# A change to a kernel

A Trainium2 kernel in Tile. Each change is traced through the code before it is run; then its result is given, and at the end why.

## The inputs

From the reference program:

~~~python
kernel_name = 'mk_perceiver_d1_seqx_r2_7e8c6c'
~~~

The reference program's inputs, by name, type and shape:

~~~text
x: float32 [4, 128, 1024]
ctx_2048: float32 [4, 2048, 1024]
L0_xattn_Wq: float32 [1024, 1024]
L0_xattn_bq: float32 [1024]
L0_xattn_Wkv: float32 [1024, 2048]
L0_xattn_bkv: float32 [2048]
L0_xattn_Wp: float32 [1024, 1024]
L0_xattn_bp: float32 [1024]
L0_attn_Wq: float32 [1024, 1024]
L0_attn_bq: float32 [1024]
L0_attn_Wk: float32 [1024, 1024]
L0_attn_bk: float32 [1024]
L0_attn_Wv: float32 [1024, 1024]
L0_attn_bv: float32 [1024]
L0_attn_Wo: float32 [1024, 1024]
L0_attn_bo: float32 [1024]
L0_ffn_gate_up_packed: int32 [5632, 128]
L0_ffn_gate_up_scales: float16 [8, 5632]
L0_ffn_down_packed: int32 [1024, 352]
L0_ffn_down_scales: float16 [22, 1024]
~~~

## The kernel

This version passes the check below. Parts that the changes do not touch are left out, as marked.

~~~python
import math
from contextlib import ExitStack
import numpy as np
import concourse.bass as bass
import concourse.tile as tile
from concourse import bass_isa, mybir
from concourse._compat import with_exitstack
from concourse.bass import ts
from concourse.masks import make_causal_mask, make_identity
F32 = mybir.dt.float32
BF16 = mybir.dt.bfloat16
F16 = mybir.dt.float16
I32 = mybir.dt.int32
I16 = mybir.dt.int16
# ... lines 15 to 17 left out
AX = mybir.AxisListType
PSUM = bass.MemoryType.PSUM
DRAM = bass.MemoryType.DRAM
P = 128
B, S, C = 4, 128, 1024
NT = B * S // P
NC = C // P
H, D = 16, 64
NP = H // 2
NK = 4 * 2048
KB = NK // 512
KT = NK // P
KC = 2048
NKC = NK // KC
SC = 1024
NSC = NK // SC
# ... lines 34 to 37 left out
COPIES_DVE = (0, 4)
INNER = 2816
WORDS = INNER // 8
V_AUTO = KT - 4
TILE = 2 * NC
V_QUANT = (5, 54)
# ... lines 44 to 49 stand in the diff
FP4_UP = 16384.0
FP4_BITS = 0x8E000000 - (1 << 32)
# ... lines 52 to 78 left out
):
    nc = tc.nc
    const = ctx.enter_context(tc.tile_pool(name="const", bufs=1))
    dram = ctx.enter_context(tc.tile_pool(name="dram", bufs=1, space=DRAM))
    ident = const.tile([P, P], F32, name="ident")
    make_identity(nc, ident)
    k_d = [dram.tile([H, 2, D, KC // 2], BF16, name=f"k_d{c}") for c in range(NKC)]
    sk_d = [dram.tile([H, KC], F32, name=f"sk_d{c}") for c in range(NKC)]
    v_d = dram.tile([NK, C], F32, name="v_d")
    sv_d = dram.tile([1, C], F32, name="sv_d")
# ... lines 89 to 106 stand in the diff
            nc.vector.bn_stats(st[:, i, :], xt[:, ts(i, 512)])
        mv = pool.tile([P, 2], F32, name="ln_mv", tag="ln_mv", bufs=2)
        nc.vector.bn_aggr(mv, st)
        rstd = pool.tile([P, 1], F32, name="ln_rstd", tag="ln_rstd", bufs=2)
        nc.vector.tensor_scalar_add(rstd, mv[:, 1:2], 1e-5)
# ... lines 112 to 120 stand in the diff
    def split_hi(src, hi):
        nc.scalar.mul(hi, src, 1.0 - 0.5 / UP)
    def split_lo(src, hi, lo, df):
        nc.vector.tensor_tensor(lo, src, hi, ALU.subtract)
        nc.vector.scalar_tensor_tensor(df, lo, -1.0 - UP, src, ALU.mult, ALU.add)
    def matmul_halves(a, b, lhs, rhs):
        for k in range(NC):
            for i, ps in enumerate((a, a, b)):
                nc.tensor.matmul(
                    ps,
                    lhsT=lhs(i, k),
                    rhs=rhs(i, k),
                    start=(k == 0 and i != 1),
                    stop=(k == NC - 1 and i != 0),
                )
    def heads(t):
        return t.rearrange("p (h d) -> p h d", d=D)
    def quantise(pool, val, n, s_out, out_b, pre=1.0):
        am = pool.tile([P, n], F32, name="am", tag="am", bufs=2)
        nc.vector.tensor_reduce(am, heads(val), AX.X, ALU.max, apply_absolute_value=True)
        if pre != 1.0:
            nc.vector.tensor_scalar_mul(am, am, pre)
        nc.vector.tensor_scalar(s_out, am, 1.0 / 127.0, 1e-8, ALU.mult, ALU.max)
        rs = pool.tile([P, n], F32, name="rs", tag="rs", bufs=2)
        nc.vector.reciprocal(rs, s_out)
        if pre != 1.0:
            nc.vector.tensor_scalar_mul(rs, rs, pre)
        nc.vector.tensor_tensor(
            heads(out_b), heads(val), rs.unsqueeze(2).to_broadcast([P, n, D]), ALU.mult
        )
    xq = ExitStack()
    qpool = xq.enter_context(tc.tile_pool(name="qpool", bufs=1, side="right"))
# ... lines 153 to 237 stand in the diff
    def project(s, n, k):
        if k == 0:
            accs[s, n] = [kv_ps.tile([P, 512], F32, name=f"kv_{c}", tag="ps") for c in "ab"]
        a, b = accs[s, n]
        for i, ps in enumerate((a, a, b)):
            nc.tensor.matmul(
                ps,
                lhsT=tokens[s][i][:, k, :],
                rhs=w3[s < KT][k][i][:, ts(n, 512)],
                start=(k == 0 and i != 1),
                stop=(k == NC - 1 and i != 0),
# ... lines 249 to 255 stand in the diff
        nc.vector.scalar_tensor_tensor(f, b, -1.0 / UP, f, ALU.mult, ALU.add)
# ... lines 257 to 271 stand in the diff
        for g in range(8):
            nc.sync.dma_start(
                out=scales[ts(g, 16), :],
                in_=g_src[g0 + g % (n // 16), cols].partition_broadcast(16),
# ... lines 276 to 289 stand in the diff
            scales.unsqueeze(1).to_broadcast([P, len(by), n]),
            ALU.mult,
        )
        nc.gpsimd.dma_start(out=dst, in_=w.rearrange("p (i n) -> p i n", n=n))
    def ffn_weights():
# ... lines 295 to 300 left out
        for n in range(2):
# ... lines 302 to 307 left out
            for q in range(REST):
                w0 = P * WHOLE + 32 * q
                words, scales = load_words(
                    dn_packed, slice(w0, w0 + 32), cols, dn_scales, 8 * WHOLE + 2 * q
# ... lines 312 to 369 stand in the diff
            nc.gpsimd.dma_start(
                out=vq_d[:, :, v - 1 : v + 1, :].rearrange("p n i d -> n p (i d)"),
                in_=vq.rearrange("n p i d -> n p (i d)"),
            )
# ... lines 374 to 390 stand in the diff
        )
        if u % 2 == 1:
            c, at_tile = divmod(u, KC // P)
            group, block = divmod(at_tile // 2, SC // 256)
            half, at_block = divmod(block, SC // 512)
            at_key = 512 * group + 256 * at_block
            hs = H // 2 * n
            for j in range(2):
                nc.gpsimd.dma_start(
                    out=k_d[c][
                        hs + j : hs + H // 2 : 2, half, :, at_key : at_key + 256
                    ].rearrange("p d n -> d p n"),
# ... lines 403 to 409 stand in the diff
            nc.scalar.copy(row[:, :, e], pt)
# ... lines 411 to 419 stand in the diff
            for k in range(NC):
                for n in range(2):
                    do(TILE * (KT - 2) + 4 * k + 2 * (s - KT + 2) + n, project, s, n, k)
        else:
            for n in range(2):
# ... lines 425 to 432 stand in the diff
        do(at + lo + 1, load_tokens, s + 2)
    for s in range(V_AUTO, KT - 2):
        e = TILE * (s + 1)
        do(e - 7.8, join, s, 0)
        do(e + 0.2, join, s, 1)
        do(e + 2.2, keep_v, s)
# ... lines 439 to 448 stand in the diff
    do(at + 6.6, join, KT - 2, 1)
    for n in range(2):
        do(at + 6.7, join, KT - 1, n)
# ... lines 452 to 458 left out
        at = TILE * (KT + u)
# ... lines 460 to 474 left out
    at = TILE * (KT + 2)
# ... lines 476 to 481 left out
    for u in range(first, last):
        at = TILE * (KT + u)
        upto = -(-KT * (u + 1 - first) // (last - first))
        for i, v in enumerate(range(done, upto)):
# ... lines 486 to 494 stand in the diff
    opool = opool_s.enter_context(tc.tile_pool(name="opool", bufs=1))
# ... lines 496 to 524 stand in the diff
            h, t = units[n]
            if g == 0:
                mx = small.tile([P, NSC], F32, name="mx", tag="mx")
# ... lines 528 to 540 left out
                )
# ... lines 542 to 548 stand in the diff
                op1=ALU.max,
                accum_out=state[n]["mx"][:, g : g + 1],
# ... lines 551 to 586 left out
        def values(n, g):
# ... lines 588 to 604 left out
            if t == NT - 1:
# ... lines 606 to 609 left out
                nc.vector.scalar_tensor_tensor(
# ... lines 611 to 614 left out
                    ALU.mult,
                    ALU.mult,
                )
# ... lines 618 to 628 stand in the diff
        with tc.manual_schedule():
            for s in range(n_steps + LAG_V):
                n, g = divmod(s, NSC)
# ... lines 632 to 650 left out
    xpool = ctx.enter_context(tc.tile_pool(name="xpool", bufs=1, side="right"))
    x1 = xpool.tile([P, NT, C], F32, name="x1")
    sa_s = ExitStack()
# ... lines 654 to 667 stand in the diff
    PART = NT * GROUP
    w_src2 = [w.rearrange("(k p) n -> p k n", p=P)[:, :, ts(n, 512)] for w, n in PARTS]
    w_first = {}
    w3s = {}
    acc = {}
# ... lines 673 to 680 left out
    def load_bias(b, n):
        row = sa.tile([P, 512], F32, name="row", tag="row", bufs=3)
        nc.sync.dma_start(out=row, in_=b[ts(n, 512)].partition_broadcast(P))
# ... lines 684 to 690 stand in the diff
            pool.tile([P, 2, 512], F32R, name=f"sw_{c}", tag=f"sw_{c}")
# ... lines 692 to 694 left out
    def split_pair(h, kp):
# ... lines 696 to 698 left out
    def first_transposes(t):
        xoT = sa.tile([P, NC, P], F32, name="xoT", tag="sc", bufs=3)
        for g in range(2):
            pt = sa_ps.tile([P, 4, P], F32, name="pt", tag="pt", bufs=3)
            for i in range(4):
                nc.tensor.transpose(pt[:, i, :], xo[g][:, t, ts(i, P)], ident)
            nc.scalar.copy(xoT[:, ts(g, 4), :], pt)
        live["xoT", t] = xoT
    def first_split(t):
# ... lines 708 to 720 stand in the diff
        nc.tensor.matmul(
            acc[0, t],
# ... lines 723 to 730 left out
                sa_ps.tile([P, 512], F32, name=f"acc_{c}", tag=c) for c in "ab"
            ]
        w3 = w3s[h, k // 2]
        a, b = acc[h, t]
        for i, ps in enumerate((a, a, b)):
# ... lines 736 to 742 left out
    def join(h, t, plus, dst):
        a, b = acc.pop((h, t))
        nc.vector.scalar_tensor_tensor(dst, a, 1.0 + 1.0 / UP, plus, ALU.mult, ALU.add)
        nc.vector.scalar_tensor_tensor(dst, b, -1.0 / UP, dst, ALU.mult, ALU.add)
# ... lines 747 to 758 left out
    def normalise(t, up=1.0):
# ... lines 760 to 763 left out
        nc.scalar.activation(rstd, rstd, AF.Sqrt)
        nc.vector.reciprocal(rstd, rstd)
        xn = live["xn", t] = sa.tile([P, C], F32, name="xn", tag="sc", bufs=3)
# ... lines 767 to 779 stand in the diff
        f = live["f", h, t] = sa.tile([P, 512], F32, name="f", tag="f", bufs=1)
        join(h, t, row[0], f)
# ... lines 782 to 798 left out
        pt = sa_ps.tile([P, 4, P], F32, name="pt", tag="pt", bufs=3)
# ... lines 800 to 834 left out
        pt = sa_ps.tile([P, 4, P], F32, name="pt", tag="pt", bufs=3)
# ... lines 836 to 839 left out
    def causal_values(t, n, q):
# ... lines 841 to 851 left out
        if q == 1:
            sm = live.pop(("sm", t, n))
            nc.vector.reciprocal(sm, sm)
# ... lines 855 to 862 stand in the diff
    cs = sa.tile([P, 2, D], F32, name="cs")
    mask = sa.tile([P, P], BF16, name="mask")
    rows = {}
    def keep(key, fn, *args):
        rows[key] = fn(*args)
    with tc.manual_schedule():
# ... lines 869 to 878 left out
        for h, (w, n) in enumerate(PARTS):
# ... lines 880 to 898 left out
            for t in range(NT):
# ... lines 900 to 908 left out
                elif h == 1:
# ... lines 910 to 917 stand in the diff
                    do(e + 0.2, lambda *a: join_rotary(*a, [rows[a[0]]]), h, t)
                    do(e + 6.5, rotary_transposes, h, t, "qT", 4)
                elif h in (4, 6):
# ... lines 921 to 927 left out
                    if n == 1 and t == 0:
                        do(v, half_tile, aos, "ao", n, "x0")
                    for q in range(2):
# ... lines 931 to 945 stand in the diff
    opool_s.close()
    with tc.tile_pool(name="ff_t", bufs=2) as ff_t, tc.tile_pool(name="ff", bufs=1) as ff:
        hT = [ff.tile([P, 512], F32, name=f"hT{j}", tag=f"hT{j}") for j in range(NI)]
        ss = ff.tile([P, NT, 2], F32, name="ss")
        def load_ffn(src, n):
            raw = ff_t.tile([P, C], F32, name="fw_raw", tag="fw_raw")
            nc.sync.dma_start(out=raw.rearrange("p (i n) -> p i n", n=n), in_=src)
# ... lines 953 to 1031 stand in the diff
    thetas = np.repeat(np.power(np.float32(10000.0), exps), 2)
    angles = pos * thetas[None, :]
# ... lines 1034 to 1055 left out
def kernel(**inputs):
# ... lines 1057 to 1073 left out
    args = [
        nc.dram_tensor(k, v.shape, mybir.dt.from_np(v.dtype), kind="ExternalInput").ap()
# ... lines 1076 to 1082 left out
~~~

## The check

Each version is built for the chip and then run in the instruction-level simulator with its race detector on. The run must end, and the outputs must be finite and agree with the reference within bounds. A version can fail by a data race, a semaphore race, a deadlock, NaN or inf, wrong values, a read of memory that it has not written, or a refusal by the build. The simulator fills memory that was never written with NaN and refuses most reads of bytes that still belong to an earlier tile. Tile gives a tile its slot at its first write; tiles of one tag take their slots in the order in which the code first writes them, while other ready work may be reordered; a deadlock over slots is found when the kernel is built.

## Change 1, to the kernel above

~~~diff
--- before.py
+++ after.py
@@ -44,6 +44,7 @@
 NI = INNER // P
 WHOLE = 2
 REST = (NI - 8 * WHOLE) // 2
+EARLY = 8
 LOWEST = -3.0e38
 F16_UNITS = 16777216.0
 UP = 4096.0
@@ -89,18 +90,6 @@
     vq_d = dram.tile([NP, P, KT, P], F16, name="vq_d")
     gu_d = dram.tile([2 * NI, P, NC, P], F32, name="gu_d")
     dn_d = dram.tile([2, NI // 2, P, 2, 512], F32, name="dn_d")
-    def load_row(pool, row, n, name):
-        t = pool.tile([P, n], F32, name=name)
-        nc.sync.dma_start(out=t, in_=row.partition_broadcast(P))
-        return t
-    def transpose_into(psum, dst, src, columns, scale=1.0):
-        for g in range(2):
-            pt = psum.tile([P, 4, P], F32, name="pt", tag="pt", bufs=2)
-            for i in range(4):
-                nc.tensor.transpose(pt[:, i, :], columns(src, 4 * g + i), ident)
-            nc.scalar.mul(dst[:, 4 * g : 4 * g + 4, :], pt, scale)
-    def chunk(src, k):
-        return src[:, ts(k, P)]
     def layernorm(pool, xt, xn):
         st = pool.tile([P, 2, nc.vector.BN_STATS_DIM], F32, name="ln_st", tag="ln_st", bufs=2)
         for i in range(2):
@@ -112,9 +101,6 @@
         nc.scalar.activation(rstd, rstd, AF.Sqrt)
         nc.vector.reciprocal(rstd, rstd)
         nc.vector.tensor_scalar(xn, xt, mv[:, 0:1], rstd, ALU.subtract, ALU.mult)
-    def matmul_chunks(ps, lhs, rhs):
-        for k in range(NC):
-            nc.tensor.matmul(ps, lhsT=lhs(k), rhs=rhs(k), start=(k == 0), stop=(k == NC - 1))
     def split(src, hi, lo, df):
         split_hi(src, hi)
         split_lo(src, hi, lo, df)
@@ -153,85 +139,104 @@
     qT = qpool.tile([P, H, NT * P], BF16, name="qT")
     sq = qpool.tile([P, NT, H], F32, name="sq")
     nsq = qpool.tile([P, NT, H], F32, name="nsq")
+    early_s = ExitStack()
+    early = early_s.enter_context(tc.tile_pool(name="kv_early", bufs=2, side="right"))
+    q_s = ExitStack()
+    q_t = q_s.enter_context(tc.tile_pool(name="q_t", bufs=2, side="right"))
     kvstack = ExitStack()
     kv_w = kvstack.enter_context(tc.tile_pool(name="kv_w", bufs=1))
-    ident_b = kv_w.tile([P, P], BF16, name="ident_b")
-    make_identity(nc, ident_b)
-    vmax = kv_w.tile([P, C], F32, name="vmax", tag="vmax")
-    nc.vector.memset(vmax, 0.0)
+    kv_ps = kvstack.enter_context(tc.tile_pool(name="kv_ps", bufs=8, space=PSUM))
+    pools = {}
+    vmax = early.tile([P, C], F32, name="vmax", tag="vmax", bufs=1)
     w_src = xWkv.rearrange("(k p) n -> p k n", p=P)
-    def load_chunk(i, k, pool=kv_w, tag="w_raw"):
-        raw = pool.tile([P, C], F32, name="w_raw", tag=tag, bufs=2)
-        nc.sync.dma_start(out=raw, in_=w_src[:, k, ts(i, C)])
-        return raw
-    def halves_of_chunk():
-        return [kv_w.tile([P, C], F32R, name=f"w_{n}", tag=f"w_{n}", bufs=NC) for n in "hld"]
+    w3 = {0: [], 1: []}
+    bias = {0: [], 1: []}
+    agenda = []
+    def do(step, fn, *args):
+        agenda.append((step, len(agenda), fn, args))
+    def perform():
+        for step, _, fn, args in sorted(agenda, key=lambda a: a[:2]):
+            fn(*args)
+        agenda.clear()
+    raws, tokens, accs, fs = {}, {}, {}, {}
+    def weight_raw(i, k):
+        pool, tag = (pools["v"], "bits") if i == 0 and k % 2 else (early, "w_raw")
+        raws["w", i, k] = pool.tile([P, C], F32, name="w_raw", tag=tag, bufs=2)
+        nc.sync.dma_start(out=raws["w", i, k], in_=w_src[:, k, ts(i, C)])
+    def weight_hi(i, k):
+        w3[i].append(
+            [kv_w.tile([P, C], F32R, name=f"w_{n}", tag=f"w_{n}", bufs=NC) for n in "hld"]
+        )
+        split_hi(raws["w", i, k], w3[i][k][0])
+    def weight_lo(i, k):
+        split_lo(raws.pop(("w", i, k)), *w3[i][k])
+    def weight_up(i, k):
+        nc.scalar.mul(w3[i][k][1], w3[i][k][1], UP)
     def kv_bias(i, n):
         row = kv_w.tile([P, 512], F32, name="bkv", tag="bkv", bufs=3)
         nc.sync.dma_start(out=row, in_=xbkv[ts(2 * i + n, 512)].partition_broadcast(P))
         bias[i].append(row)
-    with tc.tile_pool(name="q_w", bufs=1) as q_w, tc.tile_pool(
-        name="q_ps", bufs=2, space=PSUM
-    ) as q_ps:
-        xts = []
-        for t in range(NT):
-            xt = q_w.tile([P, C], F32, name=f"xt{t}", tag="xt", bufs=2)
-            nc.sync.dma_start(out=xt, in_=x[ts(t, P), :])
-            xts.append(xt)
-        wq_src = xWq.rearrange("(k p) n -> p k n", p=P)
-        wqs = {}
-        for n in range(2):
-            for k in range(NC):
-                wqs[n, k] = q_w.tile([P, 512], F32, name=f"wq{n}_{k}", tag="wq", bufs=NC + 1)
-                nc.sync.dma_start(out=wqs[n, k], in_=wq_src[:, k, ts(n, 512)])
-        bq = load_row(q_w, xbq, C, "bq")
-        w3 = {0: [], 1: []}
-        bias = {0: [], 1: []}
-        for k in range(NC):
-            raw = load_chunk(1, k)
-            w3[1].append(halves_of_chunk())
-            split(raw, *w3[1][k])
-            nc.scalar.mul(w3[1][k][1], w3[1][k][1], UP)
-        for n in range(2):
-            kv_bias(1, n)
-        xnTs = []
-        for t in range(NT):
-            xn = q_w.tile([P, C], F32, name=f"xn{t}", tag="xn", bufs=1)
-            layernorm(q_w, xts[t], xn)
-            xnT = q_w.tile([P, NC, P], F32, name=f"xnT{t}")
-            transpose_into(q_ps, xnT, xn, chunk)
-            xnTs.append(xnT)
-        for n in range(2):
-            for t in range(NT):
-                ps = q_ps.tile([P, 512], F32, name="q_ps_t", tag="ps")
-                matmul_chunks(ps, lambda k: xnTs[t][:, k, :], lambda k: wqs[n, k])
-                qf = q_w.tile([P, 512], F32, name="qf", tag="qf", bufs=2)
-                nc.vector.tensor_tensor(qf, ps, bq[:, ts(n, 512)], ALU.add)
-                qn = q_w.tile([P, 512], I16, name="qn", tag="qn", bufs=2)
-                quantise(q_w, qf, 8, sq[:, t, ts(n, 8)], qn, pre=1.0 / math.sqrt(D))
-                qi = q_w.tile([P, 512], BF16, name="qi", tag="qi", bufs=2)
-                nc.scalar.copy(qi, qn)
-                pt = q_ps.tile([P, 4, P], BF16, name="q_pt", tag="ptb")
-                for p in range(4):
-                    nc.tensor.transpose(pt[:, p, :], qi[:, ts(p, P)], ident_b)
-                for j in range(2):
-                    rows = slice(D * j, D * j + D)
-                    nc.scalar.copy(qT[rows, 8 * n + j : 8 * n + 8 : 2, ts(t, P)], pt[rows])
+    q_w_s = ExitStack()
+    q_w = q_w_s.enter_context(tc.tile_pool(name="q_w", bufs=1))
+    wq_src = xWq.rearrange("(k p) n -> p k n", p=P)
+    xts, xns, xnTs, qps, qns, wqs, bqs, xpts = {}, {}, {}, {}, {}, {}, {}, {}
+    def load_x_of_q(t):
+        xts[t] = early.tile([P, C], F32, name=f"xt{t}", tag="c_raw")
+        nc.sync.dma_start(out=xts[t], in_=x[ts(t, P), :])
+    def load_wq(n, k):
+        wqs[n, k] = q_w.tile([P, 512], F32, name=f"wq{n}_{k}", tag="wq", bufs=NC + 1)
+        nc.sync.dma_start(out=wqs[n, k], in_=wq_src[:, k, ts(n, 512)])
+    def load_bq():
+        bqs[0] = early.tile([P, C], F32, name="bq", tag="c_l2", bufs=1)
+        nc.sync.dma_start(out=bqs[0], in_=xbq.partition_broadcast(P))
+    def norm_of_x(t):
+        xns[t] = early.tile([P, C], F32, name=f"xn{t}", tag="c_h2", bufs=1)
+        layernorm(q_t, xts.pop(t), xns[t])
+    def transposes_of_x(t):
+        xn = xns.pop(t)
+        xpts[t] = []
+        for g in range(2):
+            pt = kv_ps.tile([P, 4, P], F32, name="pt", tag="ps")
+            for i in range(4):
+                nc.tensor.transpose(pt[:, i, :], xn[:, ts(4 * g + i, P)], ident)
+            xpts[t].append(pt)
+    def copies_of_x(t):
+        xnTs[t] = q_w.tile([P, NC, P], F32, name=f"xnT{t}")
+        for g, pt in enumerate(xpts.pop(t)):
+            nc.scalar.copy(xnTs[t][:, ts(g, 4), :], pt)
+    def project_q(n, t, k):
+        if k == 0:
+            qps[n, t] = kv_ps.tile([P, 512], F32, name="q_ps", tag="ps")
+        nc.tensor.matmul(
+            qps[n, t], lhsT=xnTs[t][:, k, :], rhs=wqs[n, k], start=(k == 0), stop=(k == NC - 1)
+        )
+    def quantise_q(n, t):
+        qf = q_t.tile([P, 512], F32, name="qf", tag="qf")
+        nc.vector.tensor_tensor(qf, qps.pop((n, t)), bqs[0][:, ts(n, 512)], ALU.add)
+        qns[n, t] = q_t.tile([P, 512], I16, name="qn", tag="qn")
+        quantise(q_t, qf, 8, sq[:, t, ts(n, 8)], qns[n, t], pre=1.0 / math.sqrt(D))
+    def transpose_q(n, t):
+        qns[n, t, "T"] = q_t.tile([P, NP // 2, P], I16, name="qnT", tag="qnT")
+        nc.sync.dma_start_transpose(out=qns[n, t, "T"], in_=qns.pop((n, t)))
+    def store_q(n, t):
+        qnT = qns.pop((n, t, "T"))
+        for j in range(2):
+            rows = slice(D * j, D * j + D)
+            nc.scalar.copy(qT[rows, 8 * n + j : 8 * n + 8 : 2, ts(t, P)], qnT[rows])
+    def double_q():
         nc.vector.tensor_scalar_mul(nsq, sq, -1.0)
         nc.scalar.dma_start(out=qT[D:P, 0:H:2, :], in_=qT[0:D, 0:H:2, :])
         nc.scalar.dma_start(out=qT[0:D, 1:H:2, :], in_=qT[D:P, 1:H:2, :])
-    kv_c = kvstack.enter_context(tc.tile_pool(name="kv_c", bufs=3))
-    kv_t = kvstack.enter_context(tc.tile_pool(name="kv_t", bufs=2))
-    kv_only = ExitStack()
-    kv_v = kv_only.enter_context(tc.tile_pool(name="kv_v", bufs=2))
-    kv_ps = kvstack.enter_context(tc.tile_pool(name="kv_ps", bufs=8, space=PSUM))
     raws, tokens, accs, fs = {}, {}, {}, {}
     def load_tokens(s):
         if s < 2 * KT:
-            raws[s] = kv_c.tile([P, NC, P], F32, name="c_raw", tag="c_raw", bufs=2)
+            raws[s] = early.tile([P, NC, P], F32, name="c_raw", tag="c_raw")
             nc.sync.dma_start(out=raws[s], in_=ctxT[s % KT])
     def tokens_hi(s):
-        tokens[s] = [kv_c.tile([P, NC, P], F32R, name=f"c_{n}", tag=f"c_{n}") for n in "hld"]
+        pool = pools["c"] if s % 3 == 1 else early
+        tokens[s] = [
+            pool.tile([P, NC, P], F32R, name=f"c_{n}", tag=f"c_{n}{s % 3}", bufs=1) for n in "hld"
+        ]
         split_hi(raws[s], tokens[s][0])
     def tokens_lo(s):
         split_lo(raws.pop(s), *tokens[s])
@@ -249,7 +254,7 @@
             )
     def join(s, n):
         if n == 0:
-            fs[s] = kv_t.tile([P, C], F32, name="f", tag="f")
+            fs[s] = pools["t"].tile([P, C], F32, name="f", tag="f")
         f = fs[s][:, ts(n, 512)]
         a, b = accs.pop((s, n))
         nc.vector.scalar_tensor_tensor(f, a, 1.0 + 1.0 / UP, bias[s < KT][n], ALU.mult, ALU.add)
@@ -257,15 +262,15 @@
     vas = {}
     def keep_v(s):
         nc.gpsimd.dma_start(out=v_d[ts(s, P), :], in_=fs[s])
-        vas[s] = kv_v.tile([P, C], F32, name="va", tag="va", bufs=1)
+        vas[s] = pools["v"].tile([P, C], F32, name="va", tag="va", bufs=1)
         nc.scalar.activation(vas[s], fs.pop(s), AF.Abs)
     def max_v(s):
         nc.vector.tensor_tensor(vmax, vmax, vas.pop(s), ALU.max)
     shifts = kv_w.tile([P, 2], I32, name="shifts")
     nc.sync.dma_start(out=shifts, in_=nibbles)
     def load_words(src, rows, cols, g_src, g0):
-        words = kv_v.tile([P, 512], I32, name="words", tag="words")
-        scales = kv_v.tile([P, 512], F16, name="scales", tag="scales")
+        words = pools["v"].tile([P, 512], I32, name="words", tag="words")
+        scales = pools["v"].tile([P, 512], F16, name="scales", tag="scales")
         n = rows.stop - rows.start
         for at in range(0, P, n):
             nc.sync.dma_start(out=words[at : at + n, :], in_=src[rows, cols])
@@ -276,14 +281,14 @@
             )
         return words, scales
     def expand(words, scales, by, n, dst):
-        bits = kv_v.tile([P, C], I32, name="bits", tag="bits")
+        bits = pools["v"].tile([P, C], I32, name="bits", tag="bits")
         b3 = bits.rearrange("p (i n) -> p i n", n=n)
         for i, shift in enumerate(by):
             nc.vector.tensor_scalar(
                 b3[:, i, :], words, shift, 3, ALU.logical_shift_left, ALU.arith_shift_right
             )
         nc.vector.tensor_scalar(bits, bits, FP4_BITS, None, ALU.bitwise_and)
-        w = kv_w.tile([P, C], F32, name="w_ffn", tag="w_raw", bufs=2)
+        w = early.tile([P, C], F32, name="w_ffn", tag="w_raw")
         nc.vector.tensor_tensor(
             w.rearrange("p (i n) -> p i n", n=n),
             b3.bitcast(F16).rearrange("p i (n two) -> p i n two", two=2)[:, :, :, 1],
@@ -312,58 +317,109 @@
                 )
                 by = [shifts[:, i : i + 1] for i in range(2)]
                 yield expand(words, scales, by, 512, dn_d[n, 4 * WHOLE + q])
-    load_tokens(0)
-    tokens_hi(0)
-    tokens_lo(0)
+    def open_pools():
+        q_w_s.close()
+        pools["c"] = kvstack.enter_context(tc.tile_pool(name="kv_c", bufs=1))
+        pools["t"] = kvstack.enter_context(tc.tile_pool(name="kv_t", bufs=2))
+    kv_only = ExitStack()
+    def open_pool_of_v():
+        q_s.close()
+        pools["v"] = kv_only.enter_context(tc.tile_pool(name="kv_v", bufs=2))
+    do(0, load_x_of_q, 0)
+    for k in range(NC):
+        do(0.1 if k < 3 else 0.3, load_wq, 0, k)
+        do(0.6 if k == 0 else 34.6 + 0.88 * k, load_wq, 1, k)
+    do(0.2, load_x_of_q, 1)
+    for t in range(2, NT):
+        do(0.4, load_x_of_q, t)
+    do(0.5, load_bq)
+    do(0.5, nc.vector.memset, vmax, 0.0)
+    for t, at in enumerate((4, 10.5, 20, 22.6)):
+        do(at, norm_of_x, t)
+        do(9 if t == 0 else 6.85 + 8.15 * t, transposes_of_x, t)
+        do(9.1 if t == 0 else 6.95 + 8.15 * t, copies_of_x, t)
+        for n in range(2):
+            at = (10 + 8.15 * t, 42.6 + 7.05 * t)[n]
+            for k in range(NC):
+                do(at + 0.88 * k, project_q, n, t, k)
+            do(at + 7.2, quantise_q, n, t)
+            do(at + 10.7, transpose_q, n, t)
+            do(at + 15, store_q, n, t)
+    for k, at in enumerate((28, 30.5, 36.2, 38.7, 44.3, 46.8, 52.4, 54.9)):
+        do(20 if k < 2 else at - 8, weight_raw, 1, k)
+        do(at - 1.2, weight_hi, 1, k)
+        do(at, weight_lo, 1, k)
+        do(at + 2.5, weight_up, 1, k)
+    for n in range(2):
+        do(32, kv_bias, 1, n)
+        do(32, load_tokens, n)
+    do(58.2, tokens_hi, 0)
+    do(59.4, tokens_lo, 0)
+    do(62, load_tokens, 2)
+    at = 70.8
+    for s in range(2):
+        for n in range(2):
+            for k in range(NC):
+                do(at + 11.2 * s + 5.6 * n + 0.7 * k, project, s, n, k)
+    do(at - 0.05, open_pools)
+    do(at + 1.5, tokens_hi, 1)
+    do(at + 3.2, tokens_lo, 1)
+    do(at + 3.3, load_tokens, 3)
+    do(at + 6, join, 0, 0)
+    do(at + 6.3, tokens_hi, 2)
+    do(at + 7.5, tokens_lo, 2)
+    do(at + 7.6, load_tokens, 4)
+    do(at + 11.3, join, 0, 1)
+    do(at + 12.8, keep_v, 0)
+    do(at + 14, max_v, 0)
+    do(at + 17, join, 1, 0)
+    do(at + 9, double_q)
+    do(at + 9, open_pool_of_v)
+    with tc.manual_schedule():
+        perform()
     steps = ffn_weights()
-    for u in range(V_AUTO):
-        load_tokens(u + 1)
+    join(1, 1)
+    keep_v(1)
+    max_v(1)
+    for u in range(2, V_AUTO):
         tokens_hi(u + 1)
         tokens_lo(u + 1)
+        load_tokens(u + 3)
         for n in range(2):
             for k in range(NC):
                 project(u, n, k)
             join(u, n)
-        for _ in range(2 if u % 8 == 7 else 1):
+        for _ in range(2 if u % 7 == 6 else 1):
             next(steps, None)
         keep_v(u)
         max_v(u)
     vls, vis, vqs = {}, {}, {}
     kis, kTs, ksts, sks = {}, {}, {}, {}
     kv = {}
-    def weight_raw(k):
-        raws["w", k] = load_chunk(0, k, *((kv_v, "bits") if k % 2 else (kv_w, "w_raw")))
-    def weight_hi(k):
-        w3[0].append(halves_of_chunk())
-        split_hi(raws["w", k], w3[0][k][0])
-    def weight_lo(k):
-        split_lo(raws.pop(("w", k)), *w3[0][k])
-    def weight_up(k):
-        nc.scalar.mul(w3[0][k][1], w3[0][k][1], UP)
     def next_pass():
         kv_only.close()
-        kv["t"] = kv_only.enter_context(tc.tile_pool(name="kv_k", bufs=2))
+        pools["k"] = kv_only.enter_context(tc.tile_pool(name="kv_k", bufs=2))
     def scales_of_v():
-        vall = kv_t.tile([P, C], F32, name="vall", tag="f")
+        vall = pools["t"].tile([P, C], F32, name="vall", tag="f")
         nc.gpsimd.partition_all_reduce(vall, vmax, P, bass_isa.ReduceOp.max)
         kv["vall"] = vall
     def inverse_scales_of_v():
         vall = kv["vall"]
         nc.vector.tensor_scalar(vall, vall, 1.0 / 127.0, 1e-8, ALU.mult, ALU.max)
-        kv["rsv"] = kv_w.tile([P, C], F32, name="rsv", tag="vmax")
+        kv["rsv"] = early.tile([P, C], F32, name="rsv", tag="vmax", bufs=1)
         nc.vector.reciprocal(kv["rsv"], vall)
         nc.gpsimd.dma_start(out=sv_d, in_=vall[0:1, :])
     def load_v(v):
         if v < KT:
-            vls[v] = kv_w.tile([P, C], F32, name="vl", tag="w_raw", bufs=2)
+            vls[v] = early.tile([P, C], F32, name="vl", tag="w_raw")
             nc.gpsimd.dma_start(out=vls[v], in_=v_d[ts(v, P), :])
     def quantise_v(v):
-        vis[v] = kv["t"].tile([P, C], I16, name="vi", tag="vi", bufs=1)
+        vis[v] = pools["k"].tile([P, C], I16, name="vi", tag="vi", bufs=1)
         nc.vector.tensor_tensor(vis[v], vls.pop(v), kv["rsv"], ALU.mult)
         load_v(v + 2)
     def store_v(v):
         if v % 2 == 0:
-            vqs["q"] = kv["t"].tile([P, NP, 2, P], F16, name="vq", tag="vq", bufs=1)
+            vqs["q"] = pools["k"].tile([P, NP, 2, P], F16, name="vq", tag="vq", bufs=1)
         vq = vqs["q"]
         nc.scalar.copy(vq[:, :, v % 2, :], vis.pop(v).rearrange("n (p d) -> n p d", d=P))
         if v % 2 == 1:
@@ -374,17 +430,17 @@
     def quantise_k(u, n):
         c, at_tile = divmod(u, KC // P)
         if n == 0:
-            kis[u] = kv["t"].tile([P, C], I16, name="ki", tag="ki")
+            kis[u] = pools["k"].tile([P, C], I16, name="ki", tag="ki")
             if at_tile == 0:
-                sks[c] = kv_t.tile([P, H, KC // P], F32, name="sk", tag="sk")
+                sks[c] = pools["t"].tile([P, H, KC // P], F32, name="sk", tag="sk")
         f = fs[KT + u][:, ts(n, 512)]
-        quantise(kv_t, f, H // 2, sks[c][:, ts(n, H // 2), at_tile], kis[u][:, ts(n, 512)])
+        quantise(pools["t"], f, H // 2, sks[c][:, ts(n, H // 2), at_tile], kis[u][:, ts(n, 512)])
     def transpose_k(u, n):
-        kT = kTs[u, n] = kv["t"].tile([P, NP // 2, P], I16, name="kT", tag="kT", bufs=3)
+        kT = kTs[u, n] = pools["k"].tile([P, NP // 2, P], I16, name="kT", tag="kT", bufs=3)
         nc.sync.dma_start_transpose(out=kT, in_=kis[u][:, ts(n, 512)])
     def store_k(u, n):
         if u % 2 == 0:
-            ksts[n] = kv["t"].tile([P, NP // 2, 256], BF16, name="kst", tag=f"kst{n}", bufs=1)
+            ksts[n] = pools["k"].tile([P, NP // 2, 256], BF16, name="kst", tag=f"kst{n}", bufs=1)
         kst = ksts[n]
         nc.scalar.copy(
             kst.rearrange("p h (n e) -> p h n e", e=2)[:, :, :, u % 2], kTs.pop((u, n))
@@ -403,7 +459,7 @@
                     in_=kst[D * j : D * j + D],
                 )
     def key_scales(c):
-        row = kv["t"].tile([P, P, 2], F32, name="sk_row", tag="sk_row", bufs=1)
+        row = pools["k"].tile([P, P, 2], F32, name="sk_row", tag="sk_row", bufs=1)
         for e in range(2):
             pt = kv_ps.tile([P, P], F32, name="sk_pt", tag="ps")
             nc.tensor.transpose(pt, sks[c].rearrange("p h (i e) -> p e h i", e=2)[:, e], ident)
@@ -411,9 +467,19 @@
         nc.gpsimd.dma_start(
             out=sk_d[c].rearrange("h (i n) -> (h i) n", n=2 * P), in_=row.rearrange("p n e -> p (n e)")
         )
-    agenda = []
-    def do(step, fn, *args):
-        agenda.append((step, len(agenda), fn, args))
+    kts, sks_at = {}, {}
+    def open_keys():
+        early_s.close()
+        pools["keys"] = xq.enter_context(tc.tile_pool(name="at_k", bufs=1, side="right"))
+    def load_keys(h, c):
+        kt = pools["keys"].tile([P, KC // 2], BF16, name=f"kt{h}_{c}", tag="kt", bufs=5)
+        nc.sync.dma_start(out=kt, in_=k_d[c][h].rearrange("f d n -> (f d) n"))
+        kts[h, c] = kt
+    def load_scales(h, g):
+        t = pools["keys"].tile([P, SC], F32, name=f"sk{h}_{g}", tag="sk", bufs=9)
+        c, half = divmod(g, 2)
+        nc.sync.dma_start(out=t, in_=sk_d[c][h, ts(half, SC)].partition_broadcast(P))
+        sks_at[h, g] = t
     for s in range(V_AUTO, 2 * KT):
         at = TILE * s
         if KT - 2 <= s < KT:
@@ -425,8 +491,6 @@
                 for k in range(NC):
                     do(at + NC * n + k, project, s, n, k)
     at = TILE * V_AUTO
-    do(at - 1, load_tokens, V_AUTO + 1)
-    do(at, load_tokens, V_AUTO + 2)
     for s, hi, lo in ((V_AUTO + 1, 0.1, 1), (V_AUTO + 2, 2, 4), (V_AUTO + 3, 16.1, 18.2), (KT, 32.3, 34.2)):
         do(at + hi, tokens_hi, s)
         do(at + lo, tokens_lo, s)
@@ -439,10 +503,10 @@
         do(e + (4.5 if s < KT - 3 else 17.5), max_v, s)
     at = TILE * (KT - 2)
     for k in range(NC):
-        do(at + (k if k < 4 else 4 * k - 10), weight_raw, k)
-        do(at + 4 * k + 4.1, weight_hi, k)
-        do(at + 4 * k + 5.7, weight_lo, k)
-        do(at + (9.6, 13.4, 17.6, 22.8, 26.6, 30.4, 35, 38.6)[k], weight_up, k)
+        do(at + (k if k < 4 else 4 * k - 10), weight_raw, 0, k)
+        do(at + 4 * k + 4.1, weight_hi, 0, k)
+        do(at + 4 * k + 5.7, weight_lo, 0, k)
+        do(at + (9.6, 13.4, 17.6, 22.8, 26.6, 30.4, 35, 38.6)[k], weight_up, 0, k)
     at = TILE * KT
     do(at - 20, kv_bias, 0, 0)
     do(at - 2.8, join, KT - 2, 0)
@@ -486,9 +550,14 @@
             do(at + 8 + 6 * i, quantise_v, v)
             do(at + 10 + 6.2 * i, store_v, v)
         done = upto
+    at = TILE * (2 * KT - 1)
+    do(at + 0.2, open_keys)
+    for c in range(NKC - 1):
+        do(at + 0.3, load_keys, 0, c)
+        for g in range(2 * c, 2 * c + 2):
+            do(at + 0.3, load_scales, 0, g)
     with tc.manual_schedule():
-        for step, _, fn, args in sorted(agenda, key=lambda a: a[:2]):
-            fn(*args)
+        perform()
     kv_only.close()
     kvstack.close()
     opool_s = ExitStack()
@@ -496,29 +565,18 @@
     xo = [opool.tile([P, NT, 512], F32, name=f"xo{n}", tag=f"x{n}") for n in range(2)]
     both = opool.tile([P, 2, C], F32, name="sv_bp", tag="x2")
     sv, bp = both[:, 0, :], both[:, 1, :]
-    nc.sync.dma_start(out=sv, in_=sv_d[0].partition_broadcast(P))
-    nc.sync.dma_start(out=bp, in_=xbp.partition_broadcast(P))
     with tc.tile_pool(name="at", bufs=2) as at, tc.tile_pool(
         name="at_s", bufs=4
     ) as small, tc.tile_pool(name="sc_ps", bufs=2, space=PSUM) as sc_ps, tc.tile_pool(
         name="at_ps", bufs=3, space=PSUM
     ) as at_ps:
-        kts, vqs, sks = {}, {}, {}
-        def load_keys(h, c):
-            kt = at.tile([P, KC // 2], BF16, name=f"kt{h}_{c}", tag="kt", bufs=5)
-            nc.sync.dma_start(out=kt, in_=k_d[c][h].rearrange("f d n -> (f d) n"))
-            kts[h, c] = kt
+        vqs = {}
         def load_values(p):
             vq = at.tile([P, KT, P], F16, name=f"vq{p}", tag="vq")
             for c in range(NKC):
                 part = ts(c, KT // NKC)
                 nc.gpsimd.dma_start(out=vq[:, part, :], in_=vq_d[p, :, part, :])
             vqs[p] = vq
-        def load_scales(h, g):
-            t = at.tile([P, SC], F32, name=f"sk{h}_{g}", tag="sk", bufs=9)
-            c, half = divmod(g, 2)
-            nc.sync.dma_start(out=t, in_=sk_d[c][h, ts(half, SC)].partition_broadcast(P))
-            sks[h, g] = t
         units = [(h, t) for h in range(H) for t in range(NT)]
         state, avs, sums = {}, {}, {}
         def scores(n, g):
@@ -542,7 +600,7 @@
             nc.vector.tensor_tensor_reduce(
                 out=state[n]["e"][-1][:, ts(g % (NSC // NEC), SC)],
                 in0=ps,
-                in1=sks[h, g],
+                in1=sks_at[h, g],
                 scale=1.0,
                 scalar=LOWEST,
                 op0=ALU.mult,
@@ -618,11 +676,12 @@
                 nc.vector.tensor_tensor(
                     o, o, r.unsqueeze(2).to_broadcast([P, NT, D]), ALU.mult
                 )
-        for c in range(NKC):
-            load_keys(0, c)
-            for g in range(2 * c, 2 * c + 2):
-                load_scales(0, g)
+        load_keys(0, NKC - 1)
+        for g in range(NSC - 2, NSC):
+            load_scales(0, g)
         load_values(0)
+        nc.sync.dma_start(out=sv, in_=sv_d[0].partition_broadcast(P))
+        nc.sync.dma_start(out=bp, in_=xbp.partition_broadcast(P))
         n_steps = len(units) * NSC
         def at_step(s):
             return divmod(s, NSC) if 0 <= s < n_steps else None
@@ -654,14 +713,12 @@
     x3_s = ExitStack()
     x3pool = x3_s.enter_context(tc.tile_pool(name="x3pool", bufs=1, side="right"))
     x3 = [x3pool.tile([P, NT, NC, P], F32R, name=f"x3_{c}") for c in "hld"]
+    sa_f = sa_s.enter_context(tc.tile_pool(name="sa_f", bufs=1))
     sa = sa_s.enter_context(tc.tile_pool(name="sa", bufs=1))
     sa_d = sa_s.enter_context(tc.tile_pool(name="sa_d", bufs=6))
-    sa_f = sa_s.enter_context(tc.tile_pool(name="sa_f", bufs=1))
     sa_w = sa_s.enter_context(tc.tile_pool(name="sa_w", bufs=6))
-    sa_ps = sa_s.enter_context(tc.tile_pool(name="sa_ps", bufs=2, space=PSUM))
-    agenda = []
-    def do(step, fn, *args):
-        agenda.append((step, len(agenda), fn, args))
+    sa_ps_s = ExitStack()
+    sa_ps = sa_ps_s.enter_context(tc.tile_pool(name="sa_ps", bufs=2, space=PSUM))
     PARTS = [(xWp, 0), (xWp, 1), (aWv, 0), (aWq, 0), (aWk, 0), (aWq, 1), (aWk, 1), (aWv, 1)]
     PARTS += [(aWo, 0), (aWo, 1)]
     GROUP = NC
@@ -684,7 +741,11 @@
         return row
     def load_pair(h, kp):
         raw = sa_f.tile([P, 2, 512], F32, name="w_raw", tag="w_raw", bufs=2)
-        nc.sync.dma_start(out=raw, in_=w_src2[h][:, 2 * kp : 2 * kp + 2, :])
+        if h < len(PARTS):
+            src = w_src2[h][:, 2 * kp : 2 * kp + 2, :]
+        else:
+            src = gu_d[kp].rearrange("p (two k) n -> p two (k n)", two=2)
+        nc.sync.dma_start(out=raw, in_=src)
         live["raw", h, kp] = raw
     def split_pair_hi(h, kp):
         w3s[h, kp] = [
@@ -708,13 +769,18 @@
         hi, lo, df = (x[:, t] for x in x3)
         split(live["xoT", t], hi, lo, df)
         nc.scalar.mul(lo, lo, UP)
-    def split_transposes(t, g, chunks):
-        pt = sa_ps.tile([P, 4, P], F32, name="pt", tag="pt", bufs=3)
-        for i, c in enumerate(chunks):
-            nc.tensor.transpose(pt[:, i, :], c, ident)
-        hi, lo, df = (x[:, t, ts(g, 4), :] for x in x3)
-        split(pt, hi, lo, df)
-        nc.scalar.mul(lo, lo, UP)
+    def split_transposes(t, chunks):
+        pts = []
+        for g in range(2):
+            pt = sa_ps.tile([P, 4, P], F32, name="pt", tag="pt", bufs=3)
+            for i in range(4):
+                nc.tensor.transpose(pt[:, i, :], chunks[4 * g + i], ident)
+            split_hi(pt, x3[0][:, t, ts(g, 4), :])
+            pts.append(pt)
+        for g, pt in enumerate(pts):
+            split_lo(pt, *(x[:, t, ts(g, 4), :] for x in x3))
+    def scale_low(t):
+        nc.scalar.mul(x3[1][:, t], x3[1][:, t], UP)
     def first_step(t, k):
         if k == 0:
             acc[0, t] = sa_ps.tile([P, 512], F32, name="acc_a", tag="a")
@@ -767,13 +833,13 @@
         nc.vector.tensor_scalar(
             xn, x1[:, t, :], mv[:, 0:1], rstd, ALU.subtract, ALU.mult
         )
-    def xn_transposes(t, g, words=False):
+    def xn_transposes(t, words=False):
         xn = live["xn", t]
         if words:
-            cols = [xn.rearrange("p (w n) -> p w n", n=8)[:, :, 4 * g + i] for i in range(4)]
+            cols = [xn.rearrange("p (w n) -> p w n", n=8)[:, :, k] for k in range(NC)]
         else:
-            cols = [xn[:, ts(4 * g + i, P)] for i in range(4)]
-        split_transposes(t, g, cols)
+            cols = [xn[:, ts(k, P)] for k in range(NC)]
+        split_transposes(t, cols)
     def join_values(h, t, n, row):
         join(h, t, row[0], vs[n][:, t, :])
     def join_rotary(h, t, row):
@@ -855,8 +921,22 @@
             nc.vector.tensor_tensor(
                 heads(aos[n][:, t, :]), po, sm.unsqueeze(2).to_broadcast([P, 8, D]), ALU.mult
             )
-    def ao_transposes(t, g):
-        split_transposes(t, g, [aos[g][:, t, ts(i, P)] for i in range(4)])
+    def ao_transposes(t):
+        split_transposes(t, [aos[k // 4][:, t, ts(k % 4, P)] for k in range(NC)])
+    def first_gate_up():
+        for c in range(2):
+            acc["ff", c] = [sa_ps.tile([P, 512], F32, name=f"acc_{n}", tag=n) for n in "ab"]
+        for i in (0, 2, 1):
+            for c in range(2):
+                w = w3s[len(PARTS), c][i].rearrange("p k (i n) -> p (k i) n", n=P)
+                for k in range(NC):
+                    nc.tensor.matmul(
+                        acc["ff", c][i == 2],
+                        lhsT=w[:, k, :],
+                        rhs=x3[i][:, :, k, :],
+                        start=(k == 0 and i != 1),
+                        stop=(k == NC - 1 and i != 0),
+                    )
     vs, aos = {}, {}
     def half_tile(which, name, n, tag):
         which[n] = opool.tile([P, NT, 512], F32, name=f"{name}{n}", tag=tag)
@@ -910,8 +990,8 @@
                     do(e + 0.2, join_residual, h, t, n)
                     do(e + 0.3, stats, t, 1)
                     do(e + 0.4, normalise, t)
-                    for i in range(2):
-                        do(e + 7.5 + i, xn_transposes, t, i)
+                    do(e + 7.5, xn_transposes, t)
+                    do(e + 8.35, scale_low, t)
                 elif h in (2, 7):
                     do(e + 0.2, lambda *a: join_values(*a, [rows[a[0]]]), h, t, n)
                 elif h in (3, 5):
@@ -931,15 +1011,22 @@
                         do(v + 0.5 + 2 * q, causal_transposes, t, n, q)
                         do(v + 3.5 + 2 * q, causal_values, t, n, q)
                     if n == 1:
-                        for i in range(2):
-                            do(v + 10.5 + 2 * i, ao_transposes, t, i)
+                        do(v + 10.5, ao_transposes, t)
+                        do(v + 13, scale_low, t)
                 else:
                     do(e + 0.2, join_residual, h, t, n)
                     do(e + 0.3, stats, t, n)
                     if n == 1:
                         do(e + 0.4, normalise, t, FP4_UP)
-                        for i in range(2):
-                            do(e + 7.5 + i, xn_transposes, t, i, True)
+                        do(e + 7.5, xn_transposes, t, True)
+                        do(e + 8.35, scale_low, t)
+        s = PART * len(PARTS)
+        for i in range(2):
+            at = s - 26 + 10 * i
+            do(at - 9.5, load_pair, len(PARTS), i)
+            do(at - 2.5, split_pair_hi, len(PARTS), i)
+            do(at + 0.5, split_pair, len(PARTS), i)
+        do(s + 12, first_gate_up)
         for step, _, fn, args in sorted(agenda, key=lambda a: a[:2]):
             fn(*args)
     sa_s.close()
@@ -953,79 +1040,93 @@
             parts = [ff_t.tile([P, C], F32R, name=f"fw_{c}", tag=f"fw_{c}") for c in "hld"]
             split(raw, *parts)
             return [t.rearrange("p (i n) -> p i n", n=n) for t in parts]
-        def joined(pool, a, b, name):
+        def join_into(dst, a, b):
             fa = ff_t.tile([P, 512], F32, name="fa", tag="fa")
             nc.scalar.mul(fa, a, 1.0 + 1.0 / UP)
+            nc.vector.scalar_tensor_tensor(dst, b, -1.0 / UP, fa, ALU.mult, ALU.add)
+        def joined(pool, a, b, name):
             t = pool.tile([P, 512], F32, name=name, tag=name)
-            nc.vector.scalar_tensor_tensor(t, b, -1.0 / UP, fa, ALU.mult, ALU.add)
+            join_into(t, a, b)
             return t
-        with tc.tile_pool(name="ff_g", bufs=2) as ff_g, tc.tile_pool(
-            name="gu_ps", bufs=2, space=PSUM
-        ) as gu_ps:
-            for j in range(NI):
-                gu = []
-                for i, name in enumerate(("gate", "up")):
-                    w3 = load_ffn(gu_d[2 * j + i], P)
-                    a, b = (
-                        gu_ps.tile([P, 512], F32, name=f"{name}_{c}", tag=f"{name}_{c}")
-                        for c in "ab"
-                    )
-                    matmul_halves(
-                        a, b, lambda i, k: w3[i][:, k, :], lambda i, k: x3[i][:, :, k, :]
-                    )
-                    gu.append(joined(ff_g, a, b, name))
+        h3 = {}
+        def split_inner(pool, j):
+            hi, lo = (pool.tile([P, 512], F32R, name=f"h3_{c}{j}") for c in "hl")
+            nc.scalar.mul(hi, hT[j], 1.0 - 0.5 / UP)
+            nc.vector.tensor_tensor(lo, hT[j], hi, ALU.subtract)
+            nc.vector.tensor_scalar_mul(lo, lo, UP)
+            df = ff.tile([P, 512], F32R, name=f"h3_d{j}", tag=f"hT{j}")
+            nc.vector.tensor_tensor(df, hi, lo, ALU.subtract)
+            h3[j] = [hi, lo, df]
+        with tc.tile_pool(name="ff_g", bufs=2) as ff_g:
+            def inner(j, gate_ab, up_ab):
+                gate, up = joined(ff_g, *gate_ab, "gate"), joined(ff_g, *up_ab, "up")
                 sg = ff_g.tile([P, 512], F32, name="sg", tag="sg")
-                nc.scalar.activation(sg, gu[0], AF.Sigmoid)
-                nc.vector.tensor_tensor(sg, sg, gu[0], ALU.mult)
-                nc.vector.tensor_tensor(hT[j], sg, gu[1], ALU.mult)
+                nc.scalar.activation(sg, gate, AF.Sigmoid)
+                nc.vector.tensor_tensor(sg, sg, gate, ALU.mult)
+                nc.vector.tensor_tensor(hT[j], sg, up, ALU.mult)
+                if j < EARLY:
+                    split_inner(ff, j)
+            inner(0, acc["ff", 0], acc["ff", 1])
+            sa_ps_s.close()
+            with tc.tile_pool(name="gu_ps", bufs=2, space=PSUM) as gu_ps:
+                for j in range(1, NI):
+                    gu = []
+                    for i, name in enumerate(("gate", "up")):
+                        w3 = load_ffn(gu_d[2 * j + i], P)
+                        ab = [
+                            gu_ps.tile([P, 512], F32, name=f"{name}_{c}", tag=f"{name}_{c}")
+                            for c in "ab"
+                        ]
+                        matmul_halves(
+                            *ab, lambda i, k: w3[i][:, k, :], lambda i, k: x3[i][:, :, k, :]
+                        )
+                        gu.append(ab)
+                    inner(j, *gu)
         x3_s.close()
         with tc.tile_pool(name="ff_h", bufs=1) as ff_h, tc.tile_pool(
             name="y_ps", bufs=1, space=PSUM
         ) as y_ps:
-            h3 = [[ff_h.tile([P, 512], F32R, name=f"h3_{c}{j}") for c in "hl"] for j in range(NI)]
             y = ff_h.tile([P, NT, C], F32, name="y")
             for n in range(2):
                 yab = [
                     [y_ps.tile([P, 512], F32, name=f"y{t}_{c}", tag=f"y{t}_{c}") for c in "ab"]
                     for t in range(NT)
                 ]
-                for j in range(NI):
+                for q in range(NI // 2):
+                    w3 = load_ffn(dn_d[n, q], 512)
                     if n == 0:
-                        hi, lo = h3[j]
-                        nc.scalar.mul(hi, hT[j], 1.0 - 0.5 / UP)
-                        nc.vector.tensor_tensor(lo, hT[j], hi, ALU.subtract)
-                        nc.vector.tensor_scalar_mul(lo, lo, UP)
-                        df = ff.tile([P, 512], F32R, name=f"h3_d{j}", tag=f"hT{j}")
-                        nc.vector.tensor_tensor(df, hi, lo, ALU.subtract)
-                        h3[j].append(df)
-                    if j % 2 == 0:
-                        w3 = load_ffn(dn_d[n, j // 2], 512)
+                        for j in range(2 * q + 2, min(2 * q + 4, NI)):
+                            if j >= EARLY:
+                                split_inner(ff_h, j)
                     for t in range(NT):
-                        for i, ps in enumerate((yab[t][0], yab[t][0], yab[t][1])):
-                            nc.tensor.matmul(
-                                ps,
-                                lhsT=h3[j][i][:, ts(t, P)],
-                                rhs=w3[i][:, j % 2, :],
-                                start=(j == 0 and i != 1),
-                                stop=(j == NI - 1 and i != 0),
+                        for j in (2 * q, 2 * q + 1):
+                            for i, ps in enumerate((yab[t][0], yab[t][0], yab[t][1])):
+                                nc.tensor.matmul(
+                                    ps,
+                                    lhsT=h3[j][i][:, ts(t, P)],
+                                    rhs=w3[i][:, j % 2, :],
+                                    start=(j == 0 and i != 1),
+                                    stop=(j == NI - 1 and i != 0),
+                                )
+                for t in range(NT):
+                    yt = y[:, t, ts(n, 512)]
+                    join_into(yt, *yab[t])
+                    sqr = ff_h.tile([P, 512], F32, name="sqr", tag="sqr")
+                    nc.scalar.activation(sqr, yt, AF.Square, accum_out=ss[:, t, n : n + 1])
+                    if n == 1:
+                        ms = ff.tile([P, 1], F32, name="ms", tag="ms", bufs=NT)
+                        nc.vector.tensor_tensor(ms, ss[:, t, 0:1], ss[:, t, 1:2], ALU.add)
+                        nc.vector.tensor_scalar(
+                            ms, ms, 1.0 / C, 1e-6 / FP4_UP**2, ALU.mult, ALU.add
+                        )
+                        nc.scalar.activation(ms, ms, AF.Sqrt)
+                        nc.vector.reciprocal(ms, ms)
+                        for m in range(2):
+                            yt = y[:, t, ts(m, 512)]
+                            nc.vector.scalar_tensor_tensor(
+                                yt, yt, ms, x1[:, t, ts(m, 512)], ALU.mult, ALU.add
                             )
-                for t in range(NT):
-                    yt = joined(ff_h, *yab[t], "yt")
-                    nc.scalar.mul(y[:, t, ts(n, 512)], yt, FP4_UP)
-                    sqr = ff_h.tile([P, 512], F32, name="sqr", tag="sqr")
-                    nc.scalar.activation(
-                        sqr, y[:, t, ts(n, 512)], AF.Square, accum_out=ss[:, t, n : n + 1]
-                    )
-            ms = ff.tile([P, NT], F32, name="ms")
-            nc.vector.tensor_reduce(ms, ss, AX.X, ALU.add)
-            nc.vector.tensor_scalar(ms, ms, 1.0 / C, 1e-6, ALU.mult, ALU.add)
-            nc.scalar.activation(ms, ms, AF.Sqrt)
-            nc.vector.reciprocal(ms, ms)
-            for t in range(NT):
-                nc.vector.scalar_tensor_tensor(
-                    y[:, t, :], y[:, t, :], ms[:, t : t + 1], x1[:, t, :], ALU.mult, ALU.add
-                )
-                nc.sync.dma_start(out=out[ts(t, P), :], in_=y[:, t, :])
+                            nc.sync.dma_start(out=out[ts(t, P), ts(m, 512)], in_=yt)
 def _rope_table():
     pos = np.arange(S, dtype=np.float32)[:, None]
     exps = -np.arange(0, D, 2, dtype=np.float32) / np.float32(D)
~~~

### Trace

1. The hunks in order.
   - Constants: `EARLY = 8`.
   - Removed helpers: `load_row`, `transpose_into`, `chunk`, `matmul_chunks`.
   - Query and key/value setup: new right-side pools `kv_early` and `q_t`; `q_w` on the left; `kv_ps` (8 banks, tag `ps`) opened early; a timed agenda; queries transposed by DMA.
   - `tokens_*`: tags `c_h0..c_d2`, one buffer each, in `early` or `pools["c"]`.
   - `vmax`, `rsv`, `w_raw`, `vl` and `w_ffn` move to `early`.
   - `open_keys`: closes `early`, opens `at_k`, loads keys of chunks 0 to 2 ahead.
   - Attention: `sks_at`; later `sv`/`bp` loads.
   - `sa` part: pool order, separate `sa_ps_s`, `split_transposes` on both halves, `scale_low`, `first_gate_up`.
   - Feed-forward: `inner`, `split_inner`, reordered down projection, norm without `FP4_UP`, half-row stores.

2. Names. `matmul_chunks`, `load_row` and `chunk` have no printed use left. `raws, tokens, accs, fs` are bound twice, but before any agenda function runs, so closures see the second dicts. `agenda.clear()` in `perform` empties the same list that the `sa` part fills. `weight_raw` evaluates `pools["v"]` only for `i == 0` and odd k, after that pool exists.

3. Space in the query phase, in bytes.
   - const `ident`: 512.
   - `kv_w`: 24·4096 + 3·2048 + 32 = 104480.
   - `qpool`: 16384 + 512 = 16896.
   - `early`: vmax 4096, w_raw 8192, c_raw 8192, six tokens 24576 = 45056.
   - `q_t`: 4096 + 2048 + 2048 + small 384 = 8576.
   - `q_w`: 9·2048 + 4·4096 = 34816.

   The sum is 210336, below the about 208 KiB that the Trainium skill's SBUF page gives as usable.

4. Later key/value phases. `kv_c` is 12288, `kv_t` 8192 + 2048 + 128 = 10368, `kv_v` 4096 + 4096 + 2048 + 8192 = 18432. Without `q_w` and `q_t` the total is 208032. With `at_k` (5·2048 + 9·4096 = 47104) replacing `early`, and `kv_k` also 18432, it is 210080. Both fit, as far as the printed tiles show.

5. Pool nesting. On the right, `q_t` lies above `early`; `open_pool_of_v` closes it at 79.8, after `store_q(1,3)` at 42.6 + 21.15 + 15 = 78.75. `q_w` closes at 70.75, after the last `project_q` at 63.75 + 6.16 = 69.91. `early` closes at 16·127 + 0.2. Tokens 127 have 127 % 3 = 1, so they sit in `pools["c"]`; 126 is in `early` and its projection is emitted before step 16·127. `rsv` is read by `quantise_v` until u = `last`-1. The lines that set `last` are left out; `V_QUANT = (5, 54)` fits it, but this is not proved.

6. Slots in the first agenda. `wq` has 9: `load_wq(1,k)` at 34.6 + 0.88k takes the slot of `wq(0,k-1)`, last read at 34.45 + 0.88(k-1). For k = 1 that is 35.48 against 34.45; for k = 7, 40.76 against 39.73. `w_raw`: raw 2 at 28.2 follows lo 0 at 28; raw 7 at 46.9 follows lo 5 at 46.8. Both orders hold.

7. Two places emit a write before the release it needs. `load_x_of_q(2)` at 0.4 wants a `c_raw` slot (2) freed by `norm_of_x(0)` at 4. `norm_of_x(3)` at 22.6 wants `c_h2` (1 slot), freed by `transposes_of_x(2)` at 6.85 + 16.3 = 23.15. Is there a cycle?
   - For the load: sync stops at x2, with all `wq(0,k)` already issued. Vector needs only x0 for norm 0, and norm 1 needs PE transposes of xn0, which need `ident`. `bq` comes after x3, and its first reader is at 17.2, after norm 1 in vector order. No cycle.
   - For `xn3`: vector stops at its final `tensor_scalar`; its scalar `Sqrt` needs only earlier vector work. PE reaches transposes 2 through `project_q(0,1,0..5)`, which need copies 1 (scalar, 15.1) and loaded weights. PSUM slots: two pt, one q, two pt, one q, two pt make exactly 8. No cycle between engine queues.
   - Whether `manual_schedule` demands more than per-engine order is not printed; this is the open risk.

8. `c_h2`/`c_l2` reuse: `bq` is last read by `quantise_q(1,3)` at 70.95, and token 2 writes from 77.1. `load_tokens(0)` and `(1)` at 32 follow norms 2 and 3. Loads 2, 3, 4 at 62, 74.1, 78.4 follow lo 0 (59.4), lo 1 (74.0), lo 2 (78.3). The loop loads u+3 after lo(u+1), up to token 62, matching the two removed loads.

9. `next(steps)`: 58 trips plus u = 6, 13, ..., 55 (8) gives 66. The tiles are 44 gate/up and 2·(8 + 3) = 22 down, also 66. All FFN weights are written.

10. Query transpose: I16 `[P,512]` to `[P,4,P]` is the form `transpose_k` uses on the same sync stream. The Trainium skill's DMA page asks for HWDGE and 2-byte data, and SBUF as destination; all hold, and one stream transposes. The scalar copy keeps the old row and head indices.

11. `at_k`: kt uses 3 + 1 of 5, scales 6 + 2 of 9. Chunk 2 ends at u = 47, long before step 16·127; the time of `key_scales(2)` is left out.

12. `first_gate_up`: `gu_d[kp]` as `[P,2,512]` and back to `[P,8,128]` keeps chunk order. `a` starts at i = 0, k = 0 and stops at i = 1, k = 7; `b` starts and stops within i = 2. The groups use separate `a`/`b` tiles. Pair 10,0 takes the sixth slot back (8,2), whose part ends near s-32, before s-28.5. It runs at s + 12; if e for the last token tile is near s, `scale_low` at e + 8.35 precedes it.

13. `scale_low` reads lo after `split_lo` computed df. For the attention outputs it moves from v + 12.5 to v + 13; the definition of `v` is left out, while x3[t] is free from part 7's read at about 232 + 8t until part 8's read at 256 + 8t, so half a step has room.

14. Feed-forward. `sa_ps` stays open past `sa_s.close()`, so `acc["ff"]` is still held for `inner(0, ...)`; it closes before `gu_ps` takes 8 banks. `df` enters the `hT{j}` slot after both reads of hT. Down loop: q = 3 splits j = 8, 9, used at q = 4; j below 8 were split early. Flags start at j = 0 and stop at 21 on each bank. The down phase holds 16384 + 36864 + 45056 + 32768 + 57344 + 16384 + 2048 = 206848 plus small tiles; the old one held 16384 more bytes in y's `yt`, h3 terms counted alike: corrected in step 15.

15. Correction: the old phase had the same h3 total (44 tiles), plus one 2048-byte `yt`, now gone. New small tiles are `ms` (4) and `ss`, so the total does not grow.

16. Norm: y without `FP4_UP` and eps divided by `FP4_UP**2` give the same quotient; 3.7e-15 is a normal fp32 number. Row t is stored after both halves and both `ss` entries exist.

17. Weighing: no printed line yields a certain fault. The riskiest access is `xn3` in the single `c_h2` slot, closed by PE's transposes of `xn2` needing nothing behind it on vector. The forecast is a pass, with a slot deadlock at build as the main alternative.

Verdict before the run: it passes the check (chance of passing: 72 in 100).

### Result

The version passed the check.

## Why change 1 passed

A near version was refused by the build:

~~~text
ValueError: Not enough space for pool "kv_v" with 18 kb per partition, max_allocated=0 in MemoryType.SB. There was 14.3125 kb per partition left
  Pool allocated at kernel.py:324
  line 1182, in kernel: tile_perceiver(tc, *args)
~~~

From that version to this one:

~~~diff
--- before.py
+++ after.py
@@ -322,6 +322,8 @@
         pools["c"] = kvstack.enter_context(tc.tile_pool(name="kv_c", bufs=1))
         pools["t"] = kvstack.enter_context(tc.tile_pool(name="kv_t", bufs=2))
+    kv_only = ExitStack()
+    def open_pool_of_v():
+        q_s.close()
         pools["v"] = kv_only.enter_context(tc.tile_pool(name="kv_v", bufs=2))
-    kv_only = ExitStack()
     do(0, load_x_of_q, 0)
     for k in range(NC):
@@ -372,6 +374,6 @@
     do(at + 14, max_v, 0)
     do(at + 17, join, 1, 0)
-    do(at + 17.1, double_q)
-    do(at + 17.2, q_s.close)
+    do(at + 9, double_q)
+    do(at + 9, open_pool_of_v)
     with tc.manual_schedule():
         perform()
@@ -718,7 +720,4 @@
     sa_ps_s = ExitStack()
     sa_ps = sa_ps_s.enter_context(tc.tile_pool(name="sa_ps", bufs=2, space=PSUM))
-    agenda = []
-    def do(step, fn, *args):
-        agenda.append((step, len(agenda), fn, args))
     PARTS = [(xWp, 0), (xWp, 1), (aWv, 0), (aWq, 0), (aWk, 0), (aWq, 1), (aWk, 1), (aWv, 1)]
     PARTS += [(aWo, 0), (aWo, 1)]
~~~

The near version failed at the opening of `kv_v`. Before it, the printed tiles hold 512 + 104480 (`kv_w`) + 16896 (`qpool`) + 45056 (`early`) + 8576 (`q_t`) + 12288 (`kv_c`) + 10368 (`kv_t`) = 198176 bytes per partition. `kv_v` needs 4096 + 4096 + 2048 + 8192 = 18432, the message's 18 kb.

The near version opened `pools["v"]` inside `open_pools` at 70.75, while `q_s.close` came only at `at + 17.2` = 88. The message leaves 14.3125 kb, that is 14656 bytes, so `kv_v` lacked 3776. Against the skill's roughly 208 KiB, 14656 left means about 198,200 in use, which agrees with the printed sum.

`open_pool_of_v` runs `q_s.close()` first, which returns 8576 bytes: 14656 + 8576 − 18432 leaves about 4800. It runs at `at + 9` = 79.8, after the last `store_q` at 78.75 and before `keep_v(0)` at 83.6, the first user of `pools["v"]`. `double_q` moves to the same step.

The deciding rule, that pools open together must fit in a partition, comes from the message; the capacity is the skill's SBUF page.

On a chip. No chip run of this version is shown, and a pass in the simulator leaves that open.

The trace in hindsight. Steps 4 and 5 decided it: 208032 bytes with `q_w` and `q_t` closed, and `q_t` closed at 79.8 after 78.75. Step 17 instead ranked `xn3` in `c_h2` as riskiest.

Step 7 is false in "Two places emit a write before the release": `load_x_of_q(3)` at 0.4 also needs the `c_raw` slot that `norm_of_x(1)` frees at 10.5, making three. Step 14's "16384 more bytes" is false, and step 15 corrected it to 2048. Step 15 is itself false in listing `ss` among the new small tiles: `ss = ff.tile([P, NT, 2], F32, name="ss")` already stands in the kernel before the change. Its conclusion that the total does not grow still holds.

The pass settles the doubts about `manual_schedule` and a slot cycle for this build. Steps 5, 9, 11, 12 and 13 lean partly on left-out lines (`last`, the gate/up tiles, `key_scales`, `e`, `v`).

To carry over. When a change moves a pool's opening or closing within a timed agenda, add up every pool open at that moment, and check that the closed pool's last user runs before it and the opened pool's first user after it.
